# A change to a kernel

A Trainium2 kernel in raw Bass. Each change is traced through the code before it is run; then its result is given, and at the end why.

## The inputs

From the reference program:

~~~python
kernel_name = 'mk_perceiver_d4_seqx_r4_e7b688'
~~~

The reference program's inputs, by name, type and shape:

~~~text
x: float32 [32, 32, 256]
ctx_1024: float32 [32, 257, 256]
mask_BxS2_ff1: float32 [32, 257]
L0_xattn_wq: float32 [256, 256]
L0_xattn_wk: float32 [256, 256]
L0_xattn_wv: float32 [256, 256]
L0_xattn_ln_gamma: float32 [256]
L0_xattn_ln_beta: float32 [256]
L0_xattn_dense_w: float32 [256, 256]
L0_xattn_dense_b: float32 [256]
L0_attn_W_Q: float32 [256, 256]
L0_attn_W_K: float32 [256, 256]
L0_attn_W_V: float32 [256, 256]
L0_attn_W_O: float32 [256, 256]
L0_ffn_scale: float32 [256]
L0_ffn_centroids: float32 [8, 256]
L0_ffn_up_w: float32 [8, 256, 1024]
L0_ffn_down_w: float32 [8, 512, 256]
L1_xattn_ln_g: float32 [256]
L1_xattn_ln_b: float32 [256]
L1_xattn_cln_g: float32 [256]
L1_xattn_cln_b: float32 [256]
L1_xattn_Wq: float32 [256, 1024]
L1_xattn_Wkv: float32 [256, 128]
L1_xattn_Wo: float32 [1024, 256]
L1_xattn_Wff1: float32 [256, 2048]
L1_xattn_Wff2: float32 [1024, 256]
L1_attn_W_attn: float32 [1536, 256]
L1_attn_W_proj: float32 [256, 1024]
L1_ffn_gate_w: float32 [8, 256]
L1_ffn_gate_b: float32 [8]
L1_ffn_w1: float32 [8, 256, 1024]
L1_ffn_b1: float32 [8, 1024]
L1_ffn_w3: float32 [8, 256, 1024]
L1_ffn_b3: float32 [8, 1024]
L1_ffn_w2: float32 [8, 512, 256]
L1_ffn_b2: float32 [8, 256]
L1_ffn_sw1: float32 [256, 1024]
L1_ffn_sb1: float32 [1024]
L1_ffn_sw3: float32 [256, 1024]
L1_ffn_sb3: float32 [1024]
L1_ffn_sw2: float32 [512, 256]
L1_ffn_sb2: float32 [256]
L2_xattn_Wq: float32 [256, 256]
L2_xattn_bq: float32 [256]
L2_xattn_Wk: float32 [256, 256]
L2_xattn_bk: float32 [256]
L2_xattn_Wv: float32 [256, 256]
L2_xattn_bv: float32 [256]
L2_xattn_Wo: float32 [256, 256]
L2_xattn_bo: float32 [256]
L2_attn_w_q: float32 [256, 256]
L2_attn_w_k: float32 [256, 64]
L2_attn_w_v: float32 [256, 64]
L2_attn_w_o: float32 [256, 256]
L2_ffn_gate_w: float32 [8, 256]
L2_ffn_expert_w: float32 [8, 256, 256]
L3_xattn_Wq: float32 [256, 512]
L3_xattn_Wkv: float32 [256, 1024]
L3_xattn_Wout: float32 [512, 256]
L3_xattn_gm: float32 [256]
L3_xattn_bm: float32 [256]
L3_xattn_gl: float32 [256]
L3_xattn_bl: float32 [256]
L3_attn_Wq: float32 [256, 256]
L3_attn_Wk: float32 [256, 256]
L3_attn_Wv: float32 [256, 256]
L3_attn_gq: float32 [16]
L3_attn_gk: float32 [16]
L3_attn_Wo: float32 [256, 256]
L3_attn_bo: float32 [256]
L3_attn_ln_w: float32 [256]
L3_attn_ln_b: float32 [256]
L3_ffn_Wg: float32 [256, 6]
L3_ffn_bg: float32 [6]
L3_ffn_W1: float32 [6, 256, 512]
L3_ffn_b1: float32 [6, 512]
L3_ffn_W2: float32 [6, 512, 256]
L3_ffn_b2: float32 [6, 256]
~~~

## The kernel

This version passes the check below. Parts that the changes do not touch are left out, as marked.

~~~python
from contextlib import ExitStack
import concourse.bass as bass
import numpy as np
from concourse import mybir
F32 = mybir.dt.float32
ALU = mybir.AluOpType
ACT = mybir.ActivationFunctionType
AX = mybir.AxisListType
P = 128
B, S, D = 32, 32, 256
CTX = 257
NT = B * S // P
# ... lines 13 to 15 left out
LAYERS = list(range(12))
HALF = NT // 2
ROWS_BY_DVE, ROWS_BY_ACT = (4, 6, 7), ((0, 1, 2, 3), (5,))
EXPERTS = {2: (8, 3072, 0), 5: (9, 5136, D), 11: (6, 2052, D)}
# ... lines 20 to 22 left out
class Core:
    def __init__(self, nc, es, dram):
        self.nc, self.es, self.dram = nc, es, dram
        self.sems, self.stages = [], None
        self.X = self.sb("X", [P, NT, D])
# ... lines 28 to 30 left out
        self.weights = [self.sb("weights0", [P, 6426]), self.sb("weights1", [P, 10640])]
        self.consts = self.sb("consts", [P, 3 * P + NT * NT + 25])
        self.ident, self.lower = self.consts[:, 0:P], self.consts[:, P:2 * P]
        self.before = self.consts[:, 2 * P:2 * P + NT * NT].rearrange("p (a b) -> p a b", b=NT)
        self.numbers = self.consts[:, 2 * P + NT * NT:2 * P + NT * NT + 24]
        self.partition = self.consts[:, 2 * P + NT * NT + 24:2 * P + NT * NT + 25]
        self.columns = self.consts[:, 2 * P + NT * NT + 25:]
        self.eps = self.sb("eps", [P, 4])
        self.dve_step = Steps(self, "dve_step")
# ... lines 40 to 47 left out
        self.PS = es.enter_context(nc.psum_tensor("PS", [P, 8, 512], F32))
        self.consts_in = self.sem("consts_in")
# ... lines 50 to 53 left out
        self.norms = [once, mean_square, twice, once, once, once, once, once, twice, once, once]
        self.x_in = self.sem("x_in")
# ... lines 56 to 61 stand in the diff
        self.ahead_slots = [self.weights[1][:, AHEAD_AT + i * C * CTX:AHEAD_AT + (i + 1) * C * CTX].rearrange("p (c k) -> p c k", c=C) for i in range(AHEAD_SLOTS)]
        self.norm = Norm(self)
# ... lines 64 to 67 left out
    def sb(self, name, shape, es=None):
        return (es or self.es).enter_context(self.nc.sbuf_tensor(name, shape, F32))
    def sem(self, name):
        num = None if self.stages is None else STAGE_SEMS[self.stages % 2] + len(self.sems)
        self.sems.append(self.nc.alloc_semaphore(name=name, num=num))
        return self.sems[-1]
    def keep_busy(self, bank, matmuls):
        for _ in range(matmuls):
            self.nc.tensor.matmul(self.PS[:, bank, 0:2 * P], self.ident, self.consts[:, 0:2 * P], start=True, stop=True)
# ... lines 77 to 102 left out
def after_slots(layer):
    if layer not in EXPERTS:
        return 0
    n, width, extra = EXPERTS[layer]
    return 2 * width + (extra if layer == SHARED else 2 * extra)
class Arena:
    def __init__(self, core, layer):
        self.mem, self.at = core.weights[layer % 2], after_slots(layer)
# ... lines 111 to 122 left out
def load_part(core, sp, layer, part, parts):
    w, mem = core.dram[f"pack{layer}"], core.weights[layer % 2]
# ... lines 125 to 130 stand in the diff
    if layer == 3:
        for columns in (slice(0, AHEAD_AT), slice(10496, w.shape[1])):
            sp.dma_start(mem[:, columns], w[:, columns]).then_inc(core.weights_in[layer], 16)
        return
    sp.dma_start(mem[:, at:at + w.shape[1]], w).then_inc(core.weights_in[layer], 16)
    if layer == SHARED:
        n, width, extra = EXPERTS[layer]
        for part, columns in (("up", slice(0, width - 4 * D)), ("down", slice(width - 4 * D, width))):
            sp.dma_start(mem[:, columns], core.dram[f"experts{layer}_{part}"][n - 1, :, 0:columns.stop - columns.start]).then_inc(core.shared_in, 16)
class Steps:
    def __init__(self, core, name):
        self.sem, self.n, self.i = core.sem(name), 0, None
# ... lines 143 to 155 left out
class Norm:
    def __init__(self, core):
        self.core, self.use = core, -1
        self.moments_done = core.sem("norm_moments_done")
        self.std_done = core.sem("norm_std_done")
        self.shift_done = core.sem("norm_shift_done")
        self.rows_act = core.sem("norm_rows_act")
        self.rows_dve = core.sem("norm_rows_dve")
    def take(self, dve, written, tiles, early=False):
# ... lines 165 to 182 left out
        tiles = slice(HALF * half, HALF * half + HALF)
# ... lines 184 to 187 left out
        tiles = slice(HALF * half, HALF * half + HALF)
# ... lines 189 to 220 left out
class Flip:
    def __init__(self, core):
        self.core, self.use = core, 0
        self.flipped = core.sem("flipped")
        self.copied_act = core.sem("flip_copied_act")
        self.copied_dve = core.sem("flip_copied_dve")
    def tensor(self, pe, half, src=None, wait_row=None, nth=0, idle=(4, 0, 0)):
        c, nc = self.core, self.core.nc
        src, wait_row = c.H if src is None else src, wait_row or c.norm.wait_row
        bank, ahead, behind = idle
        c.keep_busy(bank, ahead)
        if nth:
            self.ready(pe, half, nth - 1)
        for ch in range(C):
            for t in range(HALF * half, HALF * half + HALF):
                if ch == 0:
                    wait_row(pe, t)
                last = nc.tensor.transpose(c.PS[:, 2 * half + ch, (t % HALF) * P:(t % HALF + 1) * P], src[:, t, ch * P:(ch + 1) * P], c.ident[:])
            last.then_inc(self.flipped, 1)
        if half == 0 and nth == 0:
            pe.drain().then_inc(c.left, 1)
        c.keep_busy(bank, behind)
    def scalar(self, act, half, dst, scale=None, bias=None, nth=0):
        c, nc = self.core, self.core.nc
        act.wait_ge(self.flipped, 4 * (self.use + nth) + 2 * half + 1)
        bank, to = c.PS[:, 2 * half, :], dst[:, 0, half * 512:(half + 1) * 512]
# ... lines 247 to 256 left out
        bank, to = c.PS[:, 2 * half + 1, :], dst[:, 1, half * 512:(half + 1) * 512]
# ... lines 258 to 267 left out
def bcast(ap, axis, n):
    shape = list(ap.shape)
    shape.insert(axis, n)
    return ap.unsqueeze(axis).to_broadcast(shape)
IDLE = {"l0a": (0, 0, 0, 0, 3, 0, 2, 0, 3), "l2a": (0, 0, 1, 3, 4, 2, 2, 2, 3), "l3a": (0, 0, 0, 0, 12, 0, 0, 3, 5)}
class SelfAttention:
    def __init__(self, core, es, name, kind, scale, kv_heads=16):
        self.core, self.name, self.kind, self.scale = core, name, kind, scale
        self.kv_heads, self.heads, self.width = kv_heads, 16 + kv_heads, (16 + kv_heads) * 16
        self.idle = IDLE[name]
        sb = lambda n, shape: core.sb(f"{name}_{n}", shape, es)
        two = lambda n, shape: [sb(f"{n}{i}", shape) for i in range(2)]
        sem = lambda n: core.sem(f"{name}_{n}")
        self.QK, self.V = sb("QK", [P, NT, 2 * D]), sb("V", [P, NT, kv_heads * 16])
        self.raw = self.QK if kv_heads == 16 else sb("raw", [P, NT, self.width])
        self.Q, self.K = self.QK[:, :, 0:D], self.QK[:, :, D:2 * D]
# ... lines 284 to 298 left out
    def project(self, pe, xT, xT_v, wqk, wv, tiles, values=True):
        nc, PS = self.core.nc, self.core.PS
# ... lines 301 to 309 left out
        nc, PS = self.core.nc, self.core.PS
# ... lines 311 to 317 left out
        nc, PS = self.core.nc, self.core.PS
# ... lines 319 to 347 left out
        nc, PS = self.core.nc, self.core.PS
# ... lines 349 to 356 left out
        nc, PS = self.core.nc, self.core.PS
# ... lines 358 to 365 left out
        nc, PS = self.core.nc, self.core.PS
# ... lines 367 to 393 left out
        to = self.blocks[t % 3][:, :, b, 0:16]
# ... lines 395 to 409 left out
        nc, PS, HT = self.core.nc, self.core.PS, self.core.HT
# ... lines 411 to 454 left out
        nc, PS = self.core.nc, self.core.PS
# ... lines 456 to 524 left out
        nc, PS, X = self.core.nc, self.core.PS, self.core.X
# ... lines 526 to 575 left out
class Rotation:
    def __init__(self, core, es, at, pairs, cos, sin, rows_ready):
        self.core, self.at, self.pairs, self.rows_ready = core, at, pairs, rows_ready
        self.cos, self.sin = (bcast(bcast(table, 1, at.heads), 1, 2) for table in (cos, sin))
        self.cosines, self.sines = ([core.sb(f"{at.name}_{n}{i}", [P, 2, at.heads, 8], es) for i in range(2)] for n in ("cosines", "sines"))
        self.cosines_done, self.sines_done = core.sem(f"{at.name}_cosines_done"), core.sem(f"{at.name}_sines_done")
# ... lines 582 to 588 left out
    def combine(self, dve, t):
# ... lines 590 to 593 left out
        if at.kv_heads == 16:
            rows = self.pairs(at.QK[:, t, :])
            first, second = rows[:, 0], rows[:, 1]
            nc.vector.tensor_tensor(first, cosines[:, 0], sines[:, 1], ALU.subtract)
            nc.vector.tensor_tensor(second, cosines[:, 1], sines[:, 0], ALU.add).then_inc(at.qk_rows, 1)
# ... lines 599 to 601 left out
        first, second = rows[:, 0], rows[:, 1]
# ... lines 603 to 605 left out
        first, second = (rows[:, k].rearrange("p (k r) d -> p k r d", r=each) for k in range(2))
        once = lambda buffer, k: bcast(buffer[:, k, 16:at.heads], 2, each)
        nc.vector.tensor_tensor(first, once(cosines, 0), once(sines, 1), ALU.subtract)
        nc.vector.tensor_tensor(second, once(cosines, 1), once(sines, 0), ALU.add).then_inc(at.qk_rows, 1)
def at_least(eng, sem, value):
# ... lines 611 to 617 stand in the diff
        self.ones = sb("ones", [P, P])
        self.tile_counts, self.before = sb("tile_counts", [P, NT, E]), sb("before", [P, NT, E])
        self.pairs = sb("pairs", [P, NT, E, NT])
# ... lines 621 to 632 stand in the diff
        self.found_row = sb("found_row", [P, T])
# ... lines 634 to 639 stand in the diff
        rows = chosen[:].rearrange("p t e -> p (t e)")
        nc.tensor.matmul(PS[:, 4, 0:n], self.core.lower, rows, start=True, stop=True)
        nc.tensor.matmul(PS[:, 4, n:2 * n], self.ones[:], rows, start=True, stop=True).then_inc(self.counted, 1)
# ... lines 643 to 649 stand in the diff
        step(nc.vector.tensor_copy(self.tile_counts[:], by_tile(PS[:, 4, n:2 * n])))
        counts = self.tile_counts[:].rearrange("p t e -> p e t")
# ... lines 652 to 671 stand in the diff
        step(nc.vector.tensor_tensor(self.ended[:], bcast(self.tiles[:], 1, T), bcast(self.core.numbers[:, 0:T], 2, E), ALU.is_le))
        step(nc.vector.reduce_sum(self.expert[:], self.ended[:], AX.X))
        step(nc.vector.tensor_scalar(self.expert[:], self.expert[:], float(E - 1), float(P), ALU.min, ALU.mult))
        nc.vector.tensor_copy(self.weight_row[:], self.expert[:]).then_inc(self.done, 1)
        dve.wait_ge(self.done, 1)
# ... lines 677 to 683 stand in the diff
            if K == 2:
                nc.gpsimd.tensor_scalar(self.names[:, k, 1, :], numbers[:, 0:NT], partition, 1.0, ALU.add, ALU.add)
        for lap in range(self.laps):
            done = nc.gpsimd.tensor_scalar(self.nobody[:, lap, :], numbers[:, 0:RING], partition, float(K * NT * P + 1), ALU.add, ALU.add)
        done.then_inc(self.named, 1)
    def mark_columns(self, dve, columns):
        nc, T, K = self.core.nc, self.T, self.K
        step = lambda instruction: self.core.dve_step(dve, instruction)
        N = K * NT
        place = self.place[:].rearrange("p k t -> p (k t)")
        dve.wait_ge(self.named, 1)
        step(nc.vector.tensor_tensor(self.held[:, :, 0:T], bcast(self.core.numbers[:, 0:T], 1, N), bcast(place, 2, T), ALU.is_le))
        nc.vector.reduce_sum(self.count_held[:], self.held[:, :, 0:T], AX.X)
        step(nc.vector.tensor_tensor(self.of_tile[:], self.held[:, :, 0:T], self.held[:, :, 1:T + 1], ALU.subtract))
        for k in range(K):
            tiles = slice(k * NT, (k + 1) * NT)
            for m in range(K):
                nc.vector.tensor_tensor(self.marked[:, tiles, m, :], self.of_tile[:, tiles, :], bcast(self.names[:, k, m, :], 2, T), ALU.mult)
        step(nc.vector.scalar_tensor_tensor(self.column[:], self.count_held[:], -float(P), place, ALU.mult, ALU.add))
        for n in range(N):
            nc.vector.tensor_scalar(columns[:, n, 0:P], self.core.columns, self.column[:, n:n + 1], None, ALU.is_equal).then_inc(self.column_done, 1)
    def find_tensor(self, pe, columns):
        nc, PS, N = self.core.nc, self.core.PS, self.K * NT
        for n in range(N):
            pe.wait_ge(self.column_done, n + 1)
            done = nc.tensor.matmul(PS[:, 5, 0:self.K * self.T], columns[:, n, 0:P], self.marked[:, n].rearrange("p m i -> p (m i)"), start=(n == 0), stop=(n == N - 1))
        done.then_inc(self.found, 1)
    def find_rows(self, dve):
        nc, PS, T, K = self.core.nc, self.core.PS, self.T, self.K
        step = lambda instruction: self.core.dve_step(dve, instruction)
        tokens, targets = PS[:, 5, (K - 1) * T:K * T], PS[:, 5, 0:T]
        dve.wait_ge(self.found, 1)
        step(nc.vector.tensor_scalar(self.found_row[:], tokens, -1.0, 0.0, ALU.add, ALU.max))
        nc.vector.tensor_copy(self.token_row[:], self.found_row[:]).then_inc(self.tokens_found, 1)
        nobody = self.nobody[:].rearrange("p a r -> p (a r)")[:, 0:T]
        dve.wait_ge(self.tokens_found, 1)
        step(nc.vector.scalar_tensor_tensor(self.found_row[:], targets, 0.0, nobody, ALU.is_equal, ALU.mult))
        step(nc.vector.scalar_tensor_tensor(self.found_row[:], targets, -1.0, self.found_row[:], ALU.add, ALU.add))
# ... lines 722 to 727 stand in the diff
def before(q, j):
    return (q, j - 1) if j else (q - 1, RING - 1)
# ... lines 730 to 739 stand in the diff
        self.trips = (self.N - RING - self.begin) // RING
        nc, T = core.nc, self.T
        up_width, extra = EXPERTS[layer][1] - 4 * D, EXPERTS[layer][2]
        sb = lambda x, shape: core.sb(f"{name}_{x}", shape, es)
        ring = lambda x, shape: [sb(f"{x}{i}", shape) for i in range(RING)]
        two = lambda x, shape: [sb(f"{x}{i}", shape) for i in range(2)]
        sem = lambda x: core.sem(f"{name}_{x}")
# ... lines 747 to 753 left out
        self.gathered = sb("gathered", [P, NT * choices, D])
# ... lines 755 to 760 left out
        self.rows_loaded, self.stored, self.up_in, self.down_in = ([sem(f"{x}{j}") for j in range(RING)] for x in ("rows_loaded", "stored", "up_in", "down_in"))
        self.flipped, self.copied, self.up_done, self.side_done = sem("flipped"), sem("copied"), sem("up_done"), sem("side_done")
        self.hidden_done, self.down_done, self.out_copied = sem("hidden_done"), sem("down_done"), sem("out_copied")
        self.gather_done = [sem(f"gather_done{g}") for g in range(4 * choices)]
        width, mem = EXPERTS[layer][1], core.weights[layer % 2]
        if shared:
            self.slots = [sb("slot0", [P, width + extra])[:], mem[:, width:2 * width + extra], sb("slot2", [P, width + extra])[:]]
        elif own_slots:
# ... lines 769 to 775 stand in the diff
    def views(self, mem):
        out, at = {}, 0
# ... lines 778 to 789 left out
    def over(self, eng, first, turn, last, steps=0):
        count = steps and eng is self.core.nc.vector
# ... lines 792 to 801 left out
        for n in range(self.begin + RING * self.trips, self.N):
            turn(*divmod(n, RING), False)
# ... lines 804 to 809 stand in the diff
        S, T, places, dram = self.S, self.T, self.places, self.core.dram
        up_dram, down_dram = (dram[f"experts{self.layer}_{x}"].rearrange("e p n -> (e p) n") for x in ("up", "down"))
        for half in range(2):
            tiles = slice(4 * half, 4 * half + 4)
# ... lines 814 to 824 stand in the diff
            if i >= RING:
                sp.wait_ge(down_read, S + i - RING + 1)
            sp.dma_start(self.slots[j][:, self.up_width:], down_dram[bass.ds(row, P), :]).then_inc(self.down_in[j], 16)
        self.gather_rows(sp, range(0, NT, 2) if self.K == 2 else range(NT // 2))
    def gather_rows(self, eng, parts):
        by_token = self.out_dram[0:self.K * NT * P, :].rearrange("(n p) d -> p n d", p=P)
        for n in range(self.N - RING, self.N):
            eng.wait_ge(self.stored[n % RING], 16 * self.nth(*divmod(n, RING)))
        for g in parts:
            eng.dma_start(self.gathered[:, 2 * g:2 * (g + 1), :], by_token[:, 2 * g:2 * (g + 1), :]).then_inc(self.gather_done[g], 16)
    def move_rows(self, pool, between=lambda: None):
        nc, S, T, places = self.core.nc, self.S, self.T, self.places
# ... lines 837 to 858 left out
    def tensor(self, pe, xT, between=lambda n: None):
        nc, PS, S, U = self.core.nc, self.core.PS, self.S, self.units
        def flip_rows(q, j):
            n = RING * q + j
            at_least(pe, self.copied, n - S)
            pe.wait_ge(self.rows_loaded[j], 16 * self.nth(q, j))
# ... lines 865 to 867 left out
        def up(q, j, shared):
# ... lines 869 to 875 stand in the diff
                    at_least(pe, (self.gate_done, self.hidden_done)[u], n)
# ... lines 877 to 886 left out
        def down(q, j, shared):
            n = RING * q + j
            w = self.shared if shared else self.weights[j]
# ... lines 890 to 896 stand in the diff
        def turn(q, j, shared):
# ... lines 898 to 914 left out
        nc, PS = self.core.nc, self.core.PS
# ... lines 916 to 927 left out
        nc, PS, S = self.core.nc, self.core.PS, self.S
# ... lines 929 to 964 left out
        nc, PS, X, S, step = self.core.nc, self.core.PS, self.core.X, self.S, self.core.dve_step
# ... lines 966 to 1027 left out
    nc, step = core.nc, core.dve_step
# ... lines 1029 to 1035 left out
    nc, PS, n = core.nc, core.PS, wg.shape[2]
    for c in range(C):
        last = nc.tensor.matmul(PS[:, 4, t * n:(t + 1) * n], xT[:, c, t * P:(t + 1) * P], wg[:, c, :], start=(c == 0), stop=(c == 1))
# ... lines 1039 to 1047 left out
def over_batches(eng, first, turn, last, enter=None, leave=None):
# ... lines 1049 to 1060 left out
class ContextNorm:
    SLOTS = 4
    def __init__(self, core):
        self.core = core
        self.mean, self.rstd = core.sb("ctx_mean", [P, B, 2]), core.sb("ctx_rstd", [P, B, 2])
        self.shift = core.sb("ctx_shift", [P, B, 2])
        self.last, self.lastT = core.sb("ctx_last", [B, D]), core.sb("ctx_lastT", [P, C, B])
        self.slot_in = [core.sem(f"ctx_slot_in{j}") for j in range(self.SLOTS)]
        self.last_in, self.stats_done = core.sem("ctx_last_in"), core.sem("ctx_stats_done")
        self.spread_done, self.std_done = core.sem("ctx_spread_done"), core.sem("ctx_std_done")
        self.ready, self.flipped, self.lastT_done = core.sem("ctx_ready"), core.sem("ctx_flipped"), core.sem("ctx_lastT_done")
        self.rows_flipped, self.rows_done, self.rows_stored = core.sem("ctx_rows_flipped"), core.sem("ctx_rows_done"), core.sem("ctx_rows_stored")
        self.rows_dram = core.nc.dram_tensor("ctx_rows_dram", (B, 2, CTX), F32).ap()
        self.loads = 0
# ... lines 1075 to 1098 left out
        nc, step = self.core.nc, self.core.dve_step
# ... lines 1100 to 1126 left out
        nc, step = self.core.nc, self.core.dve_step
# ... lines 1128 to 1144 left out
    def tensor(self, pe):
        nc = self.core.nc
        pe.wait_ge(self.ready, 1)
        for k, of in enumerate((self.rstd, self.shift)):
            for h in range(2):
                done = nc.tensor.transpose(self.core.PS[0:B, 6, (2 * k + h) * P:(2 * k + h + 1) * P], of[:, :, h], self.core.ident[:])
        done.then_inc(self.rows_flipped, 1)
        for c in range(C):
            done = nc.tensor.transpose(self.core.PS[:, 7, c * B:(c + 1) * B], self.last[:, c * P:(c + 1) * P], self.core.ident[0:B, 0:B])
        done.then_inc(self.flipped, 1)
def l0_cross(core, load_next):
    nc, PS, norm, dve_step, act_step = core.nc, core.PS, core.norm, core.dve_step, core.act_step
    R = 32
    PAIRS = P // R
    RW = R + 2
    SLOTS = 4
# ... lines 1161 to 1172 left out
        sb = lambda name, shape: core.sb("l0x_" + name, shape, es)
# ... lines 1174 to 1665 left out
    nc, norm, flip, dve_step = core.nc, core.norm, core.flip, core.dve_step
# ... lines 1667 to 1718 left out
def l0_feed_forward(core, load_next):
    nc, PS, norm, flip, dve_step = core.nc, core.PS, core.norm, core.flip, core.dve_step
    E = EXPERTS[2][0]
    w = core.arena(2)
    cent, scale, number, scale_of = w.take(C, E), w.take(D), w.take(E), w.take(C)
    with ExitStack() as es:
        ex = SortedExperts(core, es, "l0f", 2, "glu", 1, own_slots=True)
        sb = lambda n, shape: core.sb("l0f_" + n, shape, es)
# ... lines 1727 to 1729 left out
        cent2, centm2, ones = sb("cent2", [P, C, E]), sb("centm2", [P, C, E]), ex.places.ones
# ... lines 1731 to 1835 left out
        def _(dve):
# ... lines 1837 to 1845 left out
            nc.vector.tensor_tensor(centred_kv, scaled_kv[:], bcast(PS[:, 7, 0:P], 1, C), ALU.subtract).then_inc(kv_centred, 1)
# ... lines 1847 to 1854 left out
            dve_step(dve, nc.vector.tensor_reduce(least[:], dist[:], AX.X, ALU.min))
# ... lines 1856 to 1863 stand in the diff
            nc.vector.scalar_tensor_tensor(less[:], core.moments[:, :, 0], -1.0, more[:], ALU.mult, ALU.mult).then_inc(lessened, 1)
# ... lines 1865 to 1867 left out
def l1_cross(core, load_next):
    nc, PS, norm, flip, dve_step, cn = core.nc, core.PS, core.norm, core.flip, core.dve_step, core.ctx_norm
# ... lines 1870 to 1878 left out
    with ExitStack() as es:
        sb = lambda n, shape: core.sb("l1x_" + n, shape, es)
        some = lambda n, shape, k=2: [sb(f"{n}{i}", shape) for i in range(k)]
        sem = lambda n: core.sem("l1x_" + n)
# ... lines 1883 to 1891 left out
        slots = [probsT[j // 2][:, j % 2, :].rearrange("p (h d) -> p h d", h=2) for j in range(cn.SLOTS)]
# ... lines 1893 to 2213 left out
        cn.loads = B // cn.SLOTS
def l1_self(core, load_next):
    nc, PS, norm, flip = core.nc, core.PS, core.norm, core.flip
    SETS, DH = 4, 16
    QB = SETS * C
    PAIRS = 2 * NT
# ... lines 2220 to 2228 left out
        sb = lambda n, shape: core.sb("l1a_" + n, shape, es)
        two = lambda n, shape: [sb(f"{n}{i}", shape) for i in range(2)]
        sem = lambda n: core.sem("l1a_" + n)
# ... lines 2232 to 2468 left out
def l1_feed_forward(core, load_next):
    nc, PS, norm, flip, dve_step = core.nc, core.PS, core.norm, core.flip, core.dve_step
    E = EXPERTS[5][0] - 1
    w = core.arena(5)
    wg, bg, number = w.take(C, E), w.take(E), w.take(E)
    with ExitStack() as es:
        ex = SortedExperts(core, es, "l1f", 5, "swiglu", 2, shared=True)
        sb = lambda n, shape: core.sb("l1f_" + n, shape, es)
        scores, biased = sb("scores", [P, NT, E]), sb("biased", [P, NT, E])
        first, second, chosen = sb("first", [P, NT, E]), sb("second", [P, NT, E]), sb("chosen", [P, NT, E])
        share = [sb(f"share{k}", [P, NT]) for k in range(2)]
        best, place, total = sb("best", [P, NT]), sb("place", [P, NT]), sb("total", [P, NT])
        routed, chosen_done = core.sem("l1f_routed"), core.sem("l1f_chosen_done")
# ... lines 2482 to 2567 left out
def l2_cross(core, load_next):
    nc, PS, norm, flip, dve_step = core.nc, core.PS, core.norm, core.flip, core.dve_step
# ... lines 2570 to 2576 left out
    R = 32
    with ExitStack() as es:
        sb = lambda n, shape: core.sb("l2x_" + n, shape, es)
        some = lambda n, shape, k=2: [sb(f"{n}{i}", shape) for i in range(k)]
        sem = lambda n: core.sem("l2x_" + n)
# ... lines 2582 to 2852 left out
    nc, norm, flip, dve_step = core.nc, core.norm, core.flip, core.dve_step
# ... lines 2854 to 2917 left out
def l2_feed_forward(core, load_next):
    nc, PS, norm, flip, dve_step = core.nc, core.PS, core.norm, core.flip, core.dve_step
    E = 8
    w = core.arena(8)
    experts, wg, number = w.take(C, E * D), w.take(C, E), w.take(E)
    with ExitStack() as es:
        sb = lambda n, shape: core.sb("l2f_" + n, shape, es)
# ... lines 2925 to 3010 left out
def l3_cross(core, load_next):
    nc, PS, norm, flip, cn = core.nc, core.PS, core.norm, core.flip, core.ctx_norm
# ... lines 3013 to 3021 left out
    with ExitStack() as es:
        sb = lambda n, shape: core.sb("l3x_" + n, shape, es)
        two = lambda n, shape: [sb(f"{n}{i}", shape) for i in range(2)]
        sem = lambda n: core.sem("l3x_" + n)
# ... lines 3026 to 3237 left out
        def _(dve):
# ... lines 3239 to 3288 left out
            for tiles in ((0, 1), (2, 3), (4, 5), (6,), (7,)):
                first, n = tiles[0], len(tiles)
# ... lines 3291 to 3296 left out
        def _(pool):
# ... lines 3298 to 3321 left out
            def weights(b):
# ... lines 3323 to 3340 left out
def l3_self(core, load_next):
    nc, norm, flip, dve_step = core.nc, core.norm, core.flip, core.dve_step
# ... lines 3343 to 3347 left out
    with ExitStack() as es:
# ... lines 3349 to 3360 left out
        block = core.block
        @block.sync
# ... lines 3363 to 3368 stand in the diff
            pe.wait_ge(core.weights_in[10], 16)
            flip.ready(pe, 0)
# ... lines 3371 to 3415 left out
        def _(dve):
# ... lines 3417 to 3429 left out
            for t in range(NT + 2):
# ... lines 3431 to 3439 left out
                if t >= 2:
                    u = t - 2
                    dve.wait_ge(products_done, u + 1)
                    nc.vector.reduce_sum(gates[:, u, :], products[u % 2][:].rearrange("p (h d) -> p h d", d=16), AX.X).then_inc(gates_done, 1)
# ... lines 3444 to 3452 left out
def l3_feed_forward(core, load_next):
    nc, PS, norm, flip, dve_step = core.nc, core.PS, core.norm, core.flip, core.dve_step
    E = EXPERTS[11][0]
# ... lines 3456 to 3465 stand in the diff
        gap_done, odds_done, weighed = core.sem("l3f_gap_done"), core.sem("l3f_odds_done"), core.sem("l3f_weighed")
        block = core.block
        @block.sync
        def _(sp):
# ... lines 3470 to 3472 left out
            for g in range(NT // 2):
                rows = slice(2 * g * P, 2 * (g + 1) * P)
                sp.wait_ge(ex.summed, g + 1)
                sp.dma_start(core.dram["out"][rows, :].rearrange("(t p) d -> p t d", p=P), core.X[:, 2 * g:2 * g + 2, :]).then_inc(out_stored, 16)
# ... lines 3477 to 3482 stand in the diff
        def _(pe):
            flip.tensor(pe, 0, idle=(4, 1, 2))
            flip.tensor(pe, 1, idle=(4, 0, 3))
            core.enter(pe)
# ... lines 3487 to 3496 stand in the diff
            norm.scalar(act)
# ... lines 3498 to 3507 left out
        def _(dve):
# ... lines 3509 to 3516 left out
            first_best(core, dve, logits, number, best, place, first)
# ... lines 3518 to 3528 stand in the diff
            nc.vector.tensor_tensor(odds[:], odds[:], best[:], ALU.mult).then_inc(weighed, 1)
# ... lines 3530 to 3532 left out
def begin(core):
    nc, block = core.nc, core.block
    @block.sync
    def _(sp):
        for first, last, done in zip(FIRST_PARTS, FIRST_PARTS[1:], (core.weights_in[0], core.vectors_in)):
            sp.dma_start(core.weights[0][:, first:last], core.dram["pack0"][:, first:last]).then_inc(done, 16)
# ... lines 3539 to 3543 left out
def program(nc, dram):
    with ExitStack() as es:
        core = Core(nc, es, dram)
        loads = [lambda sp, k=k: load_weights(core, sp, k) for k in LAYERS] + [lambda sp: None]
# ... lines 3548 to 3556 left out
def column(v):
# ... lines 3558 to 3645 left out
def kernel(**inputs):
# ... lines 3647 to 3650 left out
    dram = {n: nc.dram_tensor(f"in_{n}_dram", v.shape, F32, kind="ExternalInput").ap() for n, v in arrays.items()}
    dram["out"] = nc.dram_tensor("out_0_dram", (B * S, D), F32, kind="ExternalOutput").ap()
# ... lines 3653 to 3655 left out
~~~

## The check

Each version is built for the chip and then run in the instruction-level simulator with its race detector on. The run must end, and the outputs must be finite and agree with the reference within bounds. A version can fail by a data race, a semaphore race, a deadlock, NaN or inf, wrong values, a read of memory that it has not written, or a refusal by the build. The simulator fills memory that was never written with NaN and refuses most reads of bytes that still belong to an earlier tile.

## Change 1, to the kernel above

~~~diff
--- before.py
+++ after.py
@@ -56,6 +56,7 @@
         self.shared_in = self.sem("shared_in")
         self.vectors_in, self.rest_in = self.sem("vectors_in"), self.sem("rest_in")
         self.left = self.sem("left")
+        self.first_tiles_in = self.sem("first_tiles_in")
         self.ahead_in = self.sem("ahead_in")
         self.ahead = self.weights[0][:, 0:AHEAD * CTX].rearrange("p (b k) -> p b k", k=CTX)
         self.centred_kv = self.weights[0][:, AHEAD * CTX:AHEAD * CTX + C * P].rearrange("p (c n) -> p c n", c=C)
@@ -125,6 +126,12 @@
     at, n = after_slots(layer), (w.shape[1] + parts - 1) // parts
     columns = slice(part * n, min((part + 1) * n, w.shape[1]))
     sp.dma_start(mem[:, at + columns.start:at + columns.stop], w[:, columns]).then_inc(core.weights_in[layer], 16)
+def load_first_tiles(core, sp, layer, tiles):
+    n, width, extra = EXPERTS[layer]
+    mem, whole, up_width = core.weights[layer % 2], width + extra, width - 4 * D
+    for i in range(tiles):
+        sp.dma_start(mem[:, i * whole:i * whole + up_width], core.dram[f"experts{layer}_up"][i]).then_inc(core.first_tiles_in, 16)
+        sp.dma_start(mem[:, i * whole + up_width:(i + 1) * whole], core.dram[f"experts{layer}_down"][i]).then_inc(core.first_tiles_in, 16)
 def load_weights(core, sp, layer):
     w, mem = core.dram[f"pack{layer}"], core.weights[layer % 2]
     at = after_slots(layer)
@@ -611,7 +618,7 @@
     if not isinstance(value, int) or value > 0:
         eng.wait_ge(sem, value)
 class Places:
-    def __init__(self, core, es, name, experts, choices):
+    def __init__(self, core, es, name, experts, choices, near=False):
         self.core, self.E, self.K, self.T = core, experts, choices, choices * NT + experts - 1
         E, T = self.E, self.T
         sb = lambda x, shape, dt=F32: es.enter_context(core.nc.sbuf_tensor(f"{name}_{x}", shape, dt))
@@ -621,12 +628,14 @@
         self.count, self.tiles, self.start = sb("count", [P, E]), sb("tiles", [P, E]), sb("start", [P, E])
         self.places = sb("places", [P, NT, E])
         self.place = sb("place", [P, choices, NT])
-        self.ended, self.expert = sb("ended", [P, T, E]), sb("expert", [P, T])
-        self.weight_row = sb("weight_row", [P, T], mybir.dt.uint32)
+        self.ended, self.expert = sb("ended", [P, T - E, E]), sb("expert", [P, T - E])
+        self.weight_row = sb("weight_row", [P, T - E], mybir.dt.uint32)
         self.counted, self.done = core.sem(f"{name}_counted"), core.sem(f"{name}_weights_placed")
-        N = choices * NT
-        self.held, self.count_held, self.column = sb("held", [P, N, T + 1]), sb("count_held", [P, N]), sb("column", [P, N])
-        self.of_tile, self.marked = sb("of_tile", [P, N, T]), sb("marked", [P, N, choices, T])
+        N, self.by_nearness = choices * NT, near
+        self.column = sb("column", [P, N])
+        if not near:
+            self.held, self.count_held = sb("held", [P, N, T + 1]), sb("count_held", [P, N])
+            self.of_tile, self.marked = sb("of_tile", [P, N, T]), sb("marked", [P, N, choices, T])
         self.names = sb("names", [P, choices, choices, NT])
         self.laps = (T + RING - 1) // RING
         self.nobody = sb("nobody", [P, self.laps, RING])
@@ -634,6 +643,101 @@
         self.token_row, self.target_row = sb("token_row", [P, T], mybir.dt.uint32), sb("target_row", [P, T], mybir.dt.uint32)
         self.named, self.column_done, self.found = core.sem(f"{name}_named"), core.sem(f"{name}_column_done"), core.sem(f"{name}_found")
         self.tokens_found, self.targets_found = core.sem(f"{name}_tokens_found"), core.sem(f"{name}_targets_found")
+        if near:
+            self.not_first, self.so_far = sb("not_first", [P, E, NT]), sb("so_far", [P, E, NT])
+            self.later = sb("later", [P, P])
+            self.picks, self.offset = sb("picks", [P, choices, NT, E]), sb("offset", [P, E])
+            self.rank, self.lap, self.far, self.filled = sb("rank", [P, N]), sb("lap", [P, N]), sb("far", [P, N]), sb("filled", [P, N, NT - 1])
+            self.near, self.marked_near = sb("near", [P, N, E]), sb("marked_near", [P, N, choices, E])
+            self.held_far, self.of_tile_far = sb("held_far", [P, N, T - E + 1]), sb("of_tile_far", [P, N, T - E])
+            self.marked_far = sb("marked_far", [P, N, choices, T - E])
+            self.summed_up, self.near_marked, self.far_marked = core.sem(f"{name}_summed_up"), core.sem(f"{name}_near_marked"), core.sem(f"{name}_far_marked")
+            self.far_found = core.sem(f"{name}_far_found")
+    def prepare_near(self, pool):
+        nc, E, T = self.core.nc, self.E, self.T
+        pool.wait_ge(self.core.consts_in, 16)
+        nc.gpsimd.memset(self.not_first[:], 1.0)
+        nc.gpsimd.memset(self.held_far[:, :, T - E:], 0.0)
+        nc.gpsimd.tensor_tensor(self.later[:], self.core.lower, self.core.ident, ALU.add).then_inc(self.named, 1)
+        pool.wait_ge(self.named, 1)
+        nc.gpsimd.tensor_scalar(self.later[:], self.later[:], -1.0, None, ALU.add)
+        nc.gpsimd.memset(self.not_first[:, :, 0:1], 0.0).then_inc(self.named, 1)
+    def near_tensor(self, pe, chosen, chosen_done):
+        nc, PS, n, E = self.core.nc, self.core.PS, NT * self.E, self.E
+        pe.wait_ge(chosen_done, 1)
+        pe.wait_ge(self.named, 2)
+        by_tile = PS[:, 4, 0:n].rearrange("p (t e) -> p t e", e=E)
+        nc.tensor.matmul(by_tile, self.later[:], chosen, start=True, stop=False)
+        pe.wait_ge(self.summed_up, 1)
+        nc.tensor.matmul(by_tile, self.ones[:], self.so_far[:].rearrange("p e t -> p t e"), start=False, stop=True)
+        nc.tensor.matmul(PS[:, 4, n:n + E], self.ones[:], self.so_far[:, :, NT - 1], start=True, stop=True).then_inc(self.counted, 1)
+    def find_near(self, pe, columns):
+        nc, PS, N = self.core.nc, self.core.PS, self.K * NT
+        pe.wait_ge(self.near_marked, 1)
+        for n in range(N):
+            if n % 4 == 0:
+                pe.wait_ge(self.column_done, n // 4 + 1)
+            done = nc.tensor.matmul(PS[:, 5, 0:self.K * self.E], columns[:, n, 0:P], self.marked_near[:, n].rearrange("p m i -> p (m i)"), start=(n == 0), stop=(n == N - 1))
+        done.then_inc(self.found, 1)
+    def find_far(self, pe, columns):
+        nc, PS, N = self.core.nc, self.core.PS, self.K * NT
+        pe.wait_ge(self.far_marked, 1)
+        for n in range(N):
+            done = nc.tensor.matmul(PS[:, 3, 0:self.K * (self.T - self.E)], columns[:, n, 0:P], self.marked_far[:, n].rearrange("p m i -> p (m i)"), start=(n == 0), stop=(n == N - 1))
+        done.then_inc(self.far_found, 1)
+    def place_near(self, dve, both, columns):
+        nc, PS, E, T, K = self.core.nc, self.core.PS, self.E, self.T, self.K
+        step = lambda instruction: self.core.dve_step(dve, instruction)
+        N, n = K * NT, NT * E
+        ranks, counts = PS[:, 4, 0:n].rearrange("p (t e) -> p t e", e=E), PS[:, 4, n:n + E]
+        picked, flat = both.rearrange("p k t e -> p (k t) e"), lambda m: m.rearrange("p k t e -> p (k t) e")
+        names = lambda m: self.names[:, :, m, :]
+        def one_hot(group):
+            tiles = slice(4 * group, 4 * group + 4)
+            nc.vector.tensor_tensor(columns[:, tiles, 0:P], bcast(self.core.columns, 1, 4), bcast(self.column[:, tiles], 2, P), ALU.is_equal).then_inc(self.column_done, 1)
+        def mark(marked, of_tile, width, m):
+            return nc.vector.tensor_tensor(marked[:, :, m, :].rearrange("p (k t) i -> p k t i", k=K), of_tile[:, :, 0:width].rearrange("p (k t) i -> p k t i", k=K),
+                                           bcast(names(m), 3, width), ALU.mult)
+        dve.wait_ge(self.counted, 1)
+        step(nc.vector.tensor_tensor(self.picks[:], bcast(ranks, 1, K), both, ALU.mult))
+        step(nc.vector.reduce_sum(self.rank[:], flat(self.picks[:]), AX.X))
+        step(nc.vector.tensor_tensor(self.filled[:], bcast(self.core.numbers[:, 1:NT], 1, N), bcast(self.rank[:], 2, NT - 1), ALU.is_lt))
+        step(nc.vector.reduce_sum(self.lap[:], self.filled[:], AX.X))
+        step(nc.vector.scalar_tensor_tensor(self.column[:], self.lap[:], float(P), self.rank[:], ALU.mult, ALU.subtract))
+        one_hot(0)
+        step(nc.vector.scalar_tensor_tensor(self.near[:], bcast(self.lap[:], 2, E), 1.0, picked, ALU.is_lt, ALU.mult))
+        dve.wait_ge(self.named, 3)
+        mark(self.marked_near, self.near, E, 0)
+        mark(self.marked_near, self.near, E, 1).then_inc(self.near_marked, 1)
+        for group in range(1, N // 4):
+            one_hot(group)
+        self.further_tiles(dve, counts)
+        step(nc.vector.tensor_scalar(self.offset[:], self.start[:], float(P), -float(P), ALU.mult, ALU.add))
+        step(nc.vector.tensor_tensor(self.picks[:].rearrange("p k t e -> p (k t) e"), bcast(self.offset[:], 1, N), picked, ALU.mult))
+        step(nc.vector.reduce_sum(self.far[:], flat(self.picks[:]), AX.X))
+        step(nc.vector.tensor_tensor(self.far[:], self.far[:], self.rank[:], ALU.add))
+        step(nc.vector.scalar_tensor_tensor(self.far[:], self.lap[:], 1.0, self.far[:], ALU.is_ge, ALU.mult))
+        dve.wait_ge(self.found, 1)
+        step(nc.vector.tensor_scalar(self.found_row[:, 0:E], PS[:, 5, E:2 * E], -1.0, 0.0, ALU.add, ALU.max))
+        nc.vector.tensor_copy(self.token_row[:, 0:E], self.found_row[:, 0:E]).then_inc(self.tokens_found, 1)
+        step(nc.vector.tensor_tensor(self.held_far[:, :, 0:T - E], bcast(self.core.numbers[:, 0:T - E], 1, N), bcast(self.far[:], 2, T - E), ALU.is_lt))
+        step(nc.vector.tensor_tensor(self.of_tile_far[:], self.held_far[:, :, 0:T - E], self.held_far[:, :, 1:T - E + 1], ALU.subtract))
+        mark(self.marked_far, self.of_tile_far, T - E, 0)
+        mark(self.marked_far, self.of_tile_far, T - E, 1).then_inc(self.far_marked, 1)
+    def place_far(self, dve):
+        nc, PS, E, T = self.core.nc, self.core.PS, self.E, self.T
+        step = lambda instruction: self.core.dve_step(dve, instruction)
+        dve.wait_ge(self.tokens_found, 1)
+        dve.wait_ge(self.far_found, 1)
+        step(nc.vector.tensor_scalar(self.found_row[:, E:T], PS[:, 3, T - E:2 * (T - E)], -1.0, 0.0, ALU.add, ALU.max))
+        nc.vector.tensor_copy(self.token_row[:, E:T], self.found_row[:, E:T]).then_inc(self.tokens_found, 1)
+        dve.wait_ge(self.tokens_found, 2)
+        nobody = self.nobody[:].rearrange("p a r -> p (a r)")[:, 0:T]
+        for tiles, targets in ((slice(0, E), PS[:, 5, 0:E]), (slice(E, T), PS[:, 3, 0:T - E])):
+            step(nc.vector.scalar_tensor_tensor(self.found_row[:, tiles], targets, 0.0, nobody[:, tiles], ALU.is_equal, ALU.mult))
+            step(nc.vector.scalar_tensor_tensor(self.found_row[:, tiles], targets, -1.0, self.found_row[:, tiles], ALU.add, ALU.add))
+        nc.vector.tensor_copy(self.target_row[:], self.found_row[:]).then_inc(self.targets_found, 1)
+        dve.wait_ge(self.targets_found, 1)
     def tensor(self, pe, chosen, chosen_done):
         nc, PS, n = self.core.nc, self.core.PS, NT * self.E
         pe.wait_ge(chosen_done, 1)
@@ -643,7 +747,7 @@
     def place_rows(self, dve, choices):
         nc, PS, E = self.core.nc, self.core.PS, self.E
         step = lambda instruction: self.core.dve_step(dve, instruction)
-        before_tile, before_expert = self.core.before[:, 0:NT, 0:NT], self.core.before[:, 0:E, 0:E]
+        before_tile = self.core.before[:, 0:NT, 0:NT]
         n = NT * E
         by_tile = lambda bank: bank.rearrange("p (t e) -> p t e", e=E)
         dve.wait_ge(self.counted, 1)
@@ -652,20 +756,27 @@
         step(nc.vector.tensor_tensor(self.pairs[:], bcast(counts, 1, NT), bcast(before_tile, 2, E), ALU.mult))
         nc.vector.reduce_sum(self.before[:], self.pairs[:], AX.X)
         step(nc.vector.reduce_sum(self.count[:], counts, AX.X))
-        over = self.pairs[:, 0, :, :]
-        step(nc.vector.tensor_tensor(over, bcast(self.count[:], 2, NT), bcast(self.core.numbers[:, 0:NT], 1, E), ALU.is_gt))
-        step(nc.vector.reduce_sum(self.tiles[:], over, AX.X))
-        earlier = self.pairs[:, 1, :, 0:E]
-        step(nc.vector.tensor_tensor(earlier, bcast(self.tiles[:], 1, E), before_expert, ALU.mult))
-        step(nc.vector.reduce_sum(self.start[:], earlier, AX.X))
-        nc.vector.tensor_tensor(self.places[:], self.before[:], by_tile(PS[:, 4, 0:n]), ALU.add)
-        step(nc.vector.tensor_scalar(self.count[:], self.start[:], float(P), None, ALU.mult))
-        step(nc.vector.tensor_tensor(self.places[:], self.places[:], bcast(self.count[:], 1, NT), ALU.add))
+        step(nc.vector.tensor_tensor(self.places[:], self.before[:], by_tile(PS[:, 4, 0:n]), ALU.add))
+        self.further_tiles(dve, self.count[:])
+        by_expert = self.core.numbers[:, 0:E]
+        step(nc.vector.scalar_tensor_tensor(self.count[:], self.start[:], float(P), by_expert, ALU.mult, ALU.subtract))
+        step(nc.vector.tensor_scalar(self.count[:], self.count[:], float(P * (E - 1)), None, ALU.add))
+        step(nc.vector.scalar_tensor_tensor(self.before[:], self.places[:], float(P), bcast(self.count[:], 1, NT), ALU.is_ge, ALU.mult))
+        step(nc.vector.tensor_tensor(self.places[:], self.places[:], bcast(by_expert, 1, NT), ALU.add))
+        step(nc.vector.tensor_tensor(self.places[:], self.places[:], self.before[:], ALU.add))
         for k in range(self.K):
             step(nc.vector.tensor_tensor(self.before[:], self.places[:], choices[k][:], ALU.mult))
             step(nc.vector.reduce_sum(self.place[:, k, :], self.before[:], AX.X))
+    def further_tiles(self, dve, count):
+        nc, E = self.core.nc, self.E
+        step = lambda instruction: self.core.dve_step(dve, instruction)
+        over, earlier = self.pairs[:, 0, :, 1:NT], self.pairs[:, 1, :, 0:E]
+        step(nc.vector.tensor_tensor(over, bcast(count, 2, NT - 1), bcast(self.core.numbers[:, 1:NT], 1, E), ALU.is_gt))
+        step(nc.vector.reduce_sum(self.tiles[:], over, AX.X))
+        step(nc.vector.tensor_tensor(earlier, bcast(self.tiles[:], 1, E), self.core.before[:, 0:E, 0:E], ALU.mult))
+        step(nc.vector.reduce_sum(self.start[:], earlier, AX.X))
     def place_weights(self, dve):
-        nc, E, T = self.core.nc, self.E, self.T
+        nc, E, T = self.core.nc, self.E, self.T - self.E
         step = lambda instruction: self.core.dve_step(dve, instruction)
         step(nc.vector.tensor_tensor(self.tiles[:], self.tiles[:], self.start[:], ALU.add))
         step(nc.vector.tensor_scalar(self.tiles[:], self.tiles[:], float(P), None, ALU.mult))
@@ -677,7 +788,8 @@
     def name_rows(self, pool):
         nc, K, numbers, partition = self.core.nc, self.K, self.core.numbers, self.core.partition
         pool.wait_ge(self.core.consts_in, 16)
-        nc.gpsimd.memset(self.held[:, :, self.T:], 0.0)
+        if not self.by_nearness:
+            nc.gpsimd.memset(self.held[:, :, self.T:], 0.0)
         for k in range(K):
             own = numbers[:, 0:K * NT].rearrange("p (t k) -> p t k", k=K)[:, :, k]
             nc.gpsimd.tensor_scalar(self.names[:, k, 0, :], own, partition, 1.0, ALU.add, ALU.add)
@@ -722,6 +834,7 @@
         nc.vector.tensor_copy(self.target_row[:], self.found_row[:]).then_inc(self.targets_found, 1)
         dve.wait_ge(self.targets_found, 1)
 RING = 3
+FIRST_TILES = 2
 AHEAD, AHEAD_BY_PART, AHEAD_SLOTS = 22, (2, 7, 6), 9
 PARTS_4 = 6
 AHEAD_AT = 10496 - AHEAD_SLOTS * C * CTX
@@ -730,10 +843,11 @@
 def after(q, j):
     return (q, j + 1) if j < RING - 1 else (q + 1, 0)
 class SortedExperts:
-    def __init__(self, core, es, name, layer, kind, choices, shared=False, own_slots=False):
+    def __init__(self, core, es, name, layer, kind, choices, shared=False, own_slots=False, preloaded=0):
         self.core, self.name, self.kind, self.layer = core, name, kind, layer
         self.E, self.K, self.S = EXPERTS[layer][0] - shared, choices, NT * shared
-        self.places = Places(core, es, name + "_sort", self.E, choices)
+        self.preloaded = preloaded
+        self.places = Places(core, es, name + "_sort", self.E, choices, preloaded > 0)
         self.T = self.places.T
         self.N = self.S + self.T
         self.begin = self.S + 1 if shared else RING
@@ -769,7 +883,7 @@
             self.slots = [sb(f"slot{j}", [P, width + extra])[:] for j in range(RING)]
         else:
             whole = width + extra
-            self.slots = [sb("slot0", [P, whole])[:], mem[:, whole:2 * whole], mem[:, 0:whole]]
+            self.slots = [mem[:, 0:whole], mem[:, whole:2 * whole], sb("slot2", [P, whole])[:]]
         self.shared = self.views(mem[:, 0:width]) if shared else None
         self.weights = [self.views(slot) for slot in self.slots]
         self.up_width = up_width
@@ -804,6 +918,11 @@
         last()
     def nth(self, q, j):
         return q + (1 - (self.S - j + RING - 1) // RING)
+    def loads(self, q, j):
+        return self.nth(q, j) - (j < self.preloaded)
+    def wait_weights(self, pe, q, j, loaded):
+        if not isinstance(q, int) or RING * q + j >= self.preloaded:
+            pe.wait_ge(loaded[j], 16 * self.loads(q, j))
     def sorted_next(self, n, shared):
         return (not isinstance(n, int) or n + 1 < self.N) and (not shared or (isinstance(n, int) and n == self.S - 1))
     def load(self, sp, rows, wait_half):
@@ -814,11 +933,14 @@
             wait_half(sp, half)
             sp.dma_start(self.rows_dram.rearrange("(t p) d -> p t d", p=P)[:, tiles, :], rows[:, tiles, 0:D]).then_inc(self.rows_stored, 16)
         down_read = self.down_done if self.kind == "glu" else self.out_copied
-        sp.wait_ge(places.done, 1)
-        for i in range(T):
+        for i in range(self.preloaded, T):
             j = (S + i) % RING
-            row = self.core.nc.values_load(places.weight_row[0:1, i:i + 1], engines=[mybir.EngineType.SP],
-                                           skip_runtime_bounds_check_because="the number of the expert is clamped to the last one on VectorE")
+            row = i * P
+            if i == self.E:
+                sp.wait_ge(places.done, 1)
+            if i >= self.E:
+                row = self.core.nc.values_load(places.weight_row[0:1, i - self.E:i - self.E + 1], engines=[mybir.EngineType.SP],
+                                               skip_runtime_bounds_check_because="the number of the expert is clamped to the last one on VectorE")
             if i >= RING:
                 sp.wait_ge(self.hidden_done, S + i - RING + 1)
             sp.dma_start(self.slots[j][:, 0:self.up_width], up_dram[bass.ds(row, P), :]).then_inc(self.up_in[j], 16)
@@ -869,7 +991,7 @@
             n = RING * q + j
             w = self.shared if shared else self.weights[j]
             if not shared:
-                pe.wait_ge(self.up_in[j], 16 * self.nth(q, j))
+                self.wait_weights(pe, q, j, self.up_in)
                 pe.wait_ge(self.copied, n + (1 - S))
             for u in range(U):
                 if U == 2:
@@ -890,7 +1012,7 @@
             pe.wait_ge(self.hidden_done, n + 1)
             at_least(pe, self.out_copied, n)
             if not shared:
-                pe.wait_ge(self.down_in[j], 16 * self.nth(q, j))
+                self.wait_weights(pe, q, j, self.down_in)
             for m in range(4):
                 done = nc.tensor.matmul(PS[:, 7, 0:D], self.hidden[j][:, m, :], w["down"][:, m, :], start=(m == 0), stop=(m == 3))
             done.then_inc(self.down_done, 1)
@@ -1856,8 +1978,8 @@
             nc.vector.tensor_tensor(gate[:], bcast(number, 1, NT), bcast(least[:], 2, E), ALU.is_equal).then_inc(gate_done, 1)
             dve.wait_ge(gate_done, 1)
             ex.places.place_rows(dve, (gate,))
+            ex.places.mark_columns(dve, ex.gathered)
             ex.places.place_weights(dve)
-            ex.places.mark_columns(dve, ex.gathered)
             ex.places.find_rows(dve)
             dve.wait_ge(rooted, 1)
             dve_step(dve, nc.vector.reciprocal(more[:], size[:]))
@@ -3363,6 +3485,7 @@
         def _(sp):
             core.enter(sp)
             load_next(sp)
+            load_first_tiles(core, sp, 11, FIRST_TILES)
         @block.tensor
         def _(pe):
             flip.tensor(pe, 0, idle=(4, 0, 2))
@@ -3456,10 +3579,11 @@
     w = core.arena(11)
     wg, bg, number = w.take(C, E), w.take(E), w.take(E)
     with ExitStack() as es:
-        ex = SortedExperts(core, es, "l3f", 11, "gelu", 2)
+        ex = SortedExperts(core, es, "l3f", 11, "gelu", 2, preloaded=FIRST_TILES)
         sb = lambda n, shape: core.sb("l3f_" + n, shape, es)
         logits = sb("logits", [P, NT, E])
-        first, second, chosen = sb("first", [P, NT, E]), sb("second", [P, NT, E]), sb("chosen", [P, NT, E])
+        both, chosen = sb("both", [P, 2, NT, E]), sb("chosen", [P, E, NT])
+        first, second = both[:, 0], both[:, 1]
         best, next_best, place, odds = sb("best", [P, NT]), sb("next_best", [P, NT]), sb("place", [P, NT]), sb("odds", [P, NT])
         routed, chosen_done = core.sem("l3f_routed"), core.sem("l3f_chosen_done")
         out_stored = core.sem("out_stored")
@@ -3477,6 +3601,7 @@
             sp.wait_ge(out_stored, 16 * (NT // 2))
         @block.gpsimd
         def _(pool):
+            ex.places.prepare_near(pool)
             ex.places.name_rows(pool)
             ex.move_rows(pool)
         @block.tensor
@@ -3487,10 +3612,12 @@
             pe.wait_ge(core.weights_in[11], 16)
             router_tensor(core, pe, core.HT, wg, routed)
             core.keep_busy(5, 6)
-            ex.places.tensor(pe, chosen, chosen_done)
-            core.keep_busy(0, 18)
-            ex.places.find_tensor(pe, ex.gathered)
-            core.keep_busy(7, 8)
+            ex.places.near_tensor(pe, chosen[:].rearrange("p e t -> p t e"), chosen_done)
+            core.keep_busy(0, 4)
+            ex.places.find_near(pe, ex.gathered)
+            core.keep_busy(7, 3)
+            ex.places.find_far(pe, ex.gathered)
+            pe.wait_ge(core.first_tiles_in, 32 * FIRST_TILES)
             ex.tensor(pe, core.HT)
         @block.scalar
         def _(act):
@@ -3518,11 +3645,14 @@
             dve_step(dve, nc.vector.scalar_tensor_tensor(logits[:], first[:], NEG, logits[:], ALU.mult, ALU.add))
             first_best(core, dve, logits, number, next_best, place, second)
             nc.vector.tensor_tensor(odds[:], next_best[:], best[:], ALU.subtract).then_inc(gap_done, 1)
-            nc.vector.tensor_tensor(chosen[:], first[:], second[:], ALU.add).then_inc(chosen_done, 1)
-            ex.places.place_rows(dve, (first, second))
+            nc.vector.tensor_tensor(chosen[:].rearrange("p e t -> p t e"), first, second, ALU.add).then_inc(chosen_done, 1)
+            dve.wait_ge(chosen_done, 1)
+            dve.wait_ge(ex.places.named, 2)
+            flat = lambda m: m.rearrange("p e t -> p (e t)")
+            nc.vector.tensor_tensor_scan(flat(ex.places.so_far[:]), flat(ex.places.not_first[:]), flat(chosen[:]), 0.0, ALU.mult, ALU.add).then_inc(ex.places.summed_up, 1)
+            ex.places.place_near(dve, both[:], ex.gathered)
             ex.places.place_weights(dve)
-            ex.places.mark_columns(dve, ex.gathered)
-            ex.places.find_rows(dve)
+            ex.places.place_far(dve)
             dve.wait_ge(odds_done, 1)
             dve_step(dve, nc.vector.tensor_scalar(best[:], odds[:], 1.0, None, ALU.add))
             dve_step(dve, nc.vector.reciprocal(best[:], best[:]))
~~~

### Trace

1. The diff in order.
 - `Core`: new semaphore `first_tiles_in`.
 - `load_first_tiles`: DMAs into `weights[layer % 2]`, columns 0 upward.
 - `Places`: `ended`, `expert` and `weight_row` shrink to T-E. `held`, `of_tile` and `marked` exist only when not near. Near buffers and four semaphores are added.
 - New methods: `prepare_near`, `near_tensor` (bank 4), `find_near` (bank 5), `find_far` (bank 3), `place_near`, `place_far`.
 - `place_rows`, `further_tiles`, `place_weights`: tile order changes to one first tile per expert, then further tiles.
 - `SortedExperts`: slot order, `preloaded`, `loads`, `wait_weights`. `load` waits for `done` only at i == E.
 - l0f: marking precedes weights. l3_self: preload. l3f: the near path on SP, Pool, PE and DVE.

2. Preload extents. For layer 11, width 2052 and extra 256 give whole 2308 and up_width 1028. Tile 0 fills 0:1028 and 1028:2308; tile 1 fills 2308:3336 and 3336:4616. `after_slots(11)` = 4616, so pack11 begins where they end. `self.slots` is now `mem[0:2308]`, `mem[2308:4616]`, `slot2`, matching j = 0 and 1. The layer 10 arena is weights[0], and the new DMAs follow `core.enter(sp)` and `load_next`, which already writes weights[1]. Four DMAs add 64, and PE waits for `32 * FIRST_TILES` = 64, the full sum, which the Trainium skill's DMA page requires.

3. Weight semaphores in l3f (S=0, T=21, RING=3). SP starts at i=2: slot 2, no wait, `up_in[2]`=16. At i=3: slot 0 after `hidden_done`>=1, `up_in[0]`=16. PE: n=0 and 1 wait on nothing here; n=2: nth(0,2)=1 gives 16; n=3: nth=2, minus 1, gives 16; n=9: nth(3,0)=4, minus 1, gives 48, the third load of slot 0 (i=3,6,9). Last, n=20: nth(6,2)=7 gives 112; slot 2 had i=2,5,...,20, seven loads. The counts agree.

4. Does the late `places.done` wait deadlock? SP needs `hidden_done` for i=3..5, so PE must reach `ex.tensor`. PE needs `near_marked`, `column_done` 4 and `far_marked`, all incremented by DVE without waiting on SP's expert loads. `place_weights` also follows without SP. No cycle is printed.

5. Tile order in the common path. `numbers` must be multiples of 128, since names add `partition` to them and counts compare with them. Rank r, expert e: r<128 gives 128e+r; otherwise r+128e+(128*start-128e+128(E-1)), which is tile E+start+floor(r/128)-1. `further_tiles` counts `count > numbers[1:NT]`, i.e. ceil(count/128)-1 for counts up to 1024. Sums are at most (K*1024-1)/128, so 7 for K=1 and 15 for K=2, equal to T-E (15-8, 23-8, 21-6). `weight_row` is read at i-E. The slices `1:NT` and `0:E` fit `pairs [P,NT,E,NT]`. l0f's reorder is harmless: `mark_columns` does not read `tiles`.

6. Near ranks. `lower` gives exclusive earlier counts, so `later` = lower+ident-1 is -1 for strictly later partitions. The scan restarts at t=0 through `not_first` and gives inclusive counts through tile t. Rank is therefore one-based. For rank 1: lap 0, column -1; for 128: lap 0, column -128; for 129: 128<129 gives lap 1, column -1. The old column was place-128*(tile+1), in -128..-1, so `core.columns` covers these values. Rows are reversed inside a tile, but tokens and targets use the same one-hot matrices.

7. Far ranks. `far` = 128*start-128+rank. With start=0 and rank 129 this is 1: held only at tile 0, one-hot tile 0. With rank 256 it is 128: tile 0; with rank 257 it is 129: tiles 0 and 1 held, one-hot tile 1. Near rows are multiplied to zero. Column 15 of `held_far` is zeroed by Pool before the first `named` increment, so the subtraction at i=14 reads written bytes.

8. `named` reaches 1 and 2 in `prepare_near`, 3 in `name_rows`. Can `named`>=2 pass before `later` is finished? The increment is on the next Pool instruction; the GPSIMD page has each core run in sequence and completion join all eight, so the preceding write is finished too. The `not_first` overwrite is separated by `pool.wait_ge(self.named, 1)`. DVE reads `names` only after 3, and `nobody` later still. The l0f and l1f waits for 1 still match one increment.

9. Bank 4. The first matmul opens the group, the second adds with start=False, and the counts matmul then starts in other columns. The PSUM page says this clears bits, not data; the first group is closed by then. DVE waits for `counted`, on the last matmul. Shapes: ranks [P,8,6] broadcast to [P,2,8,6], matching `both` and `picks`; `filled` is [P,16,7]. `one_hot` fills [P,4,128], four groups, and PE waits for 1..4 at n=0,4,8,12. `marked_near[:, n]` is 12 wide; `marked_far[:, n]` is 30 wide.

10. Partial token rows. `tokens_found`=1 now promises only columns 0:6, with the rest at 2. Does `move_rows` read column 6 too early? Its lines are left out and unchanged. `targets_found` comes after the second copy, and a scatter must need it; RING=3 makes a gather of tile 6 before any scatter implausible, though no printed line proves it.

11. Banks 3 and 5 in `place_far`. Bank 3 held flips, and their copies precede the router through `flip.ready`. PE may enter `ex.tensor` while DVE still reads banks 3 and 5. Down uses bank 7; the flip and up banks are left out. Bank 5 had that exposure already, bank 3 is new. The printed lines show no PE write to bank 3 there.

12. Removed waiting: tile 2 goes to stack tensor `slot2` without `places.done`. SP has first passed both `wait_half` calls, so the normed rows, hence the preceding stage's residual, exist. Space: near buffers add about 1750 floats against 1376 removed, some 1.5 KiB per partition; growth is small. Pool's early writes to `not_first`, `later` and `held_far` use stack bytes at stage start, as `held`, `names` and `nobody` did, over a similar range; overlap with l3_self's readers rests on lines left out.

13. `found_row` reuse is closed by `dve.wait_ge(self.tokens_found, 2)` before the target pass, and tokens and targets take the right halves (E:2E and T-E:2(T-E) against 0:E and 0:T-E). AP arguments in place of tensors still accept `[:]`.

14. Weighing: arithmetic, counts and shapes close. The riskiest new access is DVE's read of bank 3 beside PE's expert work; `far_found` closes its producer side, and its later side rests on unprinted banks. The partial `tokens_found` is second. The forecast is a pass, with a data race as the main alternative.

Verdict before the run: it passes the check (chance of passing: 73 in 100).

### Result

The version passed the check. It also gave the right result on a Trainium2 chip.

## Why change 1 passed

A near version produced NaN or inf:

~~~text
NonfiniteError: l3f_out_dram has 64000 nan elements, 97.65625%
~~~

From that version to this one (the hunks that bear on the fault; one other is left out):

~~~diff
--- before.py
+++ after.py
@@ -648,5 +648,5 @@
             self.later = sb("later", [P, P])
             self.picks, self.offset = sb("picks", [P, choices, NT, E]), sb("offset", [P, E])
-            self.rank, self.far = sb("rank", [P, N]), sb("far", [P, N])
+            self.rank, self.lap, self.far, self.filled = sb("rank", [P, N]), sb("lap", [P, N]), sb("far", [P, N]), sb("filled", [P, N, NT - 1])
             self.near, self.marked_near = sb("near", [P, N, E]), sb("marked_near", [P, N, choices, E])
             self.held_far, self.of_tile_far = sb("held_far", [P, N, T - E + 1]), sb("of_tile_far", [P, N, T - E])
@@ -659,6 +659,7 @@
         nc.gpsimd.memset(self.not_first[:], 1.0)
         nc.gpsimd.memset(self.held_far[:, :, T - E:], 0.0)
-        nc.gpsimd.tensor_scalar(self.later[:], self.core.lower, -1.0, None, ALU.add).then_inc(self.named, 1)
+        nc.gpsimd.tensor_tensor(self.later[:], self.core.lower, self.core.ident, ALU.add).then_inc(self.named, 1)
         pool.wait_ge(self.named, 1)
+        nc.gpsimd.tensor_scalar(self.later[:], self.later[:], -1.0, None, ALU.add)
         nc.gpsimd.memset(self.not_first[:, :, 0:1], 0.0).then_inc(self.named, 1)
     def near_tensor(self, pe, chosen, chosen_done):
@@ -701,7 +702,9 @@
         step(nc.vector.tensor_tensor(self.picks[:], bcast(ranks, 1, K), both, ALU.mult))
         step(nc.vector.reduce_sum(self.rank[:], flat(self.picks[:]), AX.X))
-        step(nc.vector.tensor_scalar(self.column[:], self.rank[:], float(P), -float(P), ALU.mult, ALU.add))
+        step(nc.vector.tensor_tensor(self.filled[:], bcast(self.core.numbers[:, 1:NT], 1, N), bcast(self.rank[:], 2, NT - 1), ALU.is_lt))
+        step(nc.vector.reduce_sum(self.lap[:], self.filled[:], AX.X))
+        step(nc.vector.scalar_tensor_tensor(self.column[:], self.lap[:], float(P), self.rank[:], ALU.mult, ALU.subtract))
         one_hot(0)
-        step(nc.vector.scalar_tensor_tensor(self.near[:], bcast(self.rank[:], 2, E), float(P), picked, ALU.is_lt, ALU.mult))
+        step(nc.vector.scalar_tensor_tensor(self.near[:], bcast(self.lap[:], 2, E), 1.0, picked, ALU.is_lt, ALU.mult))
         dve.wait_ge(self.named, 3)
         mark(self.marked_near, self.near, E, 0)
~~~

The place most easily broken is the one-hot column. The old `mark_columns` gives place minus 128 times the held count, so -128 to -1, and `core.columns` is compared with that. The new code makes rank one-based through `later` = `lower` + `ident` - 1, counts full laps in `filled`/`lap`, and forms `self.lap * P - self.rank`. Ranks 1 to 128 give -1 to -128, and 129 gives -1 again: every choice matches one column.

The near version had a zero-based rank and `tensor_scalar(self.column[:], self.rank[:], float(P), -float(P), ALU.mult, ALU.add)`. Rank 0 gives -128, rank 1 gives 0, and rank 2 gives 128, so only rank 0 matches. All other choices get an all-zero one-hot row, are never found, and their rows of `out_dram` are never written before `gather_rows` reads them. The message fits: 64000 is 97.65625% of 65536, which is 256 rows of 256. The 1536 good elements are 6 rows, likely the first pick of each of the 6 experts in token tile 0 (K=2 interleaves both choices there). The rule, each rank must fall in the matched range, comes from the code; the NaN fill comes from the check's description.

The trace in hindsight. Step 6 decided it: it worked ranks 1, 128 and 129 through `lap` and `column` and compared them with the old range -128 to -1, exactly what the near version breaks. Step 7 did the same for the further tiles. Step 10 rested on the left-out lines of `move_rows` and on a guess about gather order; step 11 on unprinted flip and up banks; step 12 on left-out readers in l3_self. The pass shows that no race was reported there in the simulator, and the chip run gave the right result, but neither supplies the lines that order those accesses.

To carry over. When ranks are turned into one-hot columns by new arithmetic, compute the column for the first rank, the second, the last of a tile and the first of the next, and check each against the range the comparison table covers.
